# A change to a kernel

A Trainium2 kernel in raw Bass. Each change is traced through the code before it is run; then its result is given, and at the end why.

## The inputs

The reference program's inputs, by name, type and shape:

~~~text
x: float32 [6250, 256]
src: int32 [100000]
dst: int32 [100000]
edge_attr_64: float32 [100000, 64]
edge_weight: float32 [100000]
L0_gnn_ln_g: float32 [256]
L0_gnn_ln_b: float32 [256]
L0_gnn_Wq: float32 [256, 256]
L0_gnn_bq: float32 [256]
L0_gnn_Wk: float32 [256, 256]
L0_gnn_bk: float32 [256]
L0_gnn_Wv: float32 [256, 256]
L0_gnn_bv: float32 [256]
L0_gnn_Wo: float32 [256, 256]
L0_gnn_bo: float32 [256]
L0_gnn_Wdk: float32 [256, 64]
L0_gnn_bdk: float32 [256]
L0_gnn_Wdv: float32 [256, 64]
L0_gnn_bdv: float32 [256]
L0_ffn_Wr: float32 [256, 8]
L0_ffn_br: float32 [8]
L0_ffn_ln_g: float32 [8, 256]
L0_ffn_ln_b: float32 [8, 256]
L0_ffn_W1: float32 [8, 256, 1024]
L0_ffn_b1: float32 [8, 1024]
L0_ffn_W2: float32 [8, 1024, 256]
L0_ffn_b2: float32 [8, 256]
~~~

## The kernel

This version passes the check below. Parts that the changes do not touch are left out, as marked.

~~~python
import math
from contextlib import ExitStack
import concourse.bass as bass
from concourse import mybir
P = 128
N = 6250
E = 100000
D = 256
R = 64
NE = 8
HID = 1024
DC = D // P
KC = HID // P
NT = -(-N // P)
# ... lines 15 to 28 left out
MAX_IT = MAX_ITEMS // ITEMS_IT
FULL = ET // P
REST = ET - FULL * P
# ... lines 32 to 37 stand in the diff
BF16 = mybir.dt.bfloat16
F32R = mybir.dt.float32r
ALU = mybir.AluOpType
ACT = mybir.ActivationFunctionType
AX = mybir.AxisListType.X
def ds(start, size):
    return bass.ds(start, size)
def over_tiles(eng, count, body):
    for t in range(2):
        body(t, t, 0, False)
    with eng.Fori(1, count // 2) as i:
# ... lines 49 to 52 left out
def over_sevens(eng, body):
    for u in range(7):
        body(u, u, 0)
    with eng.Fori(1, NT // 7) as i:
        for u in range(7):
            body(7 * i + u, u, i)
def slot_free(eng, sem, n, per=1):
    if not (isinstance(n, int) and n == 0):
        eng.wait_ge(sem, n * per)
class Chain:
    def __init__(self, eng, sem):
        self.eng, self.sem, self.n = eng, sem, 0
    def __call__(self, ins):
        self.n += 1
        ins.then_inc(self.sem, 1)
        self.eng.wait_ge(self.sem, self.n)
def build_program(nc, a, out):
    ctx = ExitStack()
    with ctx:
        def dram(name, shape, dt=F32):
            return nc.dram_tensor(name, shape, dt, kind="Internal").ap()
        kv_table = dram("kv_table", [NT * P, 2 * D])
        res_table = dram("res_table", [NT * P, D])
        range_rows = dram("range_rows", [2, (FULL + 1) * P])
# ... lines 77 to 84 stand in the diff
            return in_use[-1]
        def next_phase():
            nc.clear_and_free_semaphores(in_use)
            in_use.clear()
            nc.all_engine_barrier()
        def outer(name, shape, dt=F32):
            return ctx.enter_context(nc.sbuf_tensor(name, shape, dt))
        ident = outer("ident", [P, P])
        iota_free = outer("iota_free", [P, P])
        iota_part = outer("iota_part", [P, 1])
        ones = outer("ones", [P, P])
        n_run = outer("n_run", [P, 2], I32)
        stats = outer("stats", [P, NT, 6])
        ln_s = outer("ln_s", [P, 8, NT])
        slot_i = outer("slot_i", [P, NT, 2], I32)
        w_top = outer("w_top", [P, NT, 2])
        expert_i = outer("expert_i", [1, SGS + 1], I32)
        bounds = outer("bounds", [1, NE + 2], I32)
        agg_room, q_room = ExitStack(), ExitStack()
        agg = agg_room.enter_context(nc.sbuf_tensor("agg", [P, NT * D], F32))[:, :]
        q_hi = q_room.enter_context(nc.sbuf_tensor("q_hi", [P, NT * D], F32R, side="right"))[:, :]
        q_lo = q_room.enter_context(nc.sbuf_tensor("q_lo", [P, NT * D], F32R, side="right"))[:, :]
        mean, var, rstd, rstd2, bias_r, bias_s, tmp_a, tmp_b = (ln_s[:, k, :] for k in range(8))
        def norm_scales(dve, act_sem, chain, sqrt_sem, step):
# ... lines 109 to 117 left out
            chain(dve.tensor_tensor(tmp_a, ev, od, ALU.subtract))
# ... lines 119 to 129 left out
            refine(rstd2, tmp_a)
            chain(dve.tensor_tensor(rstd2, rstd2, rstd, ALU.mult))
            chain(dve.scalar_tensor_tensor(out=bias_r, in0=mean, scalar=-1.0, in1=rstd, op0=ALU.mult, op1=ALU.mult))
            chain(dve.scalar_tensor_tensor(out=bias_s, in0=mean, scalar=-1.0, in1=rstd2, op0=ALU.mult, op1=ALU.mult))
# ... lines 134 to 137 left out
        with ExitStack() as s1:
            def sb(name, shape, dt=F32):
                return s1.enter_context(nc.sbuf_tensor(name, shape, dt))
            def ps(name, shape):
                return s1.enter_context(nc.psum_tensor(name, shape, F32))
# ... lines 143 to 185 left out
            block = s1.enter_context(nc.Block())
            G = NT // 7
            x_rows = a["x"].rearrange("(t p) d -> p t d", p=P)
            @block.sync
            def _(sp):
                for k in range(7):
                    sp.dma_start(xt[:, k * G:(k + 1) * G, :], x_rows[:, k * G:(k + 1) * G, :]).then_inc(s_x[k], 16)
                sp.dma_start(wqkv[:, :, :], a["wqkv_t"].rearrange("(c p) n -> p c n", p=P)).then_inc(s_w, 16)
                sp.dma_start(g_col[:, :], a["gnn_g"]).then_inc(s_w, 16)
                sp.dma_start(b_col[:, :], a["gnn_b"]).then_inc(s_w, 16)
                sp.dma_start(bias_in[:, :], a["bqkv"]).then_inc(s_bin, 16)
                def store(t, s, n, last):
                    sp.wait_ge(evacuated[s], 2 * (n + 1))
                    sp.dma_start(kv_table[ds(t * P, P), :], kv_out[:, s, :]).then_inc(kv_stored[s], 16)
                over_tiles(sp, NT, store)
                sp.wait_ge(kv_stored[0], 16 * (NT // 2 + 1))
                sp.wait_ge(kv_stored[1], 16 * (NT // 2))
            @block.gpsimd
            def _(pool):
                c = Chain(pool, s_const)
                c(pool.memset(ones[:, :], 1.0))
                c(pool.affine_select(out=ident[:, :], in_=ones[:, :], compare_op=ALU.is_equal, fill=0.0, base=0,
                                     pattern=[[-1, P]], channel_multiplier=1))
                c(pool.iota(iota_free[:, :], pattern=[[1, P]], base=0, channel_multiplier=0,
                            allow_small_or_imprecise_dtypes=True))
                c(pool.iota(iota_part[:, :], pattern=[[0, 1]], base=0, channel_multiplier=1,
                            allow_small_or_imprecise_dtypes=True))
# ... lines 213 to 223 left out
            def _(act):
                norm_roots(act, s_root, s_var)
                act.wait_ge(s_scales, 1)
                def normalise(t, s, n, last):
# ... lines 228 to 231 left out
                    act.activation(agg[:, ds(t * D, D)], agg[:, ds(t * D, D)], ACT.Identity,
                                   scale=tmp_a[:, ds(t, 1)], bias=bias_r[:, ds(t, 1)]).then_inc(res_made, 1)
                def round_turned(s, n):
# ... lines 235 to 238 left out
                    act.activation(turned_hi[:, s, :], tp[:, s, 0:D], ACT.Copy).then_inc(rounded[s], 1)
# ... lines 240 to 254 left out
            def _(dve):
# ... lines 256 to 279 left out
                def copy(s, n):
                    slot_free(dve, projected[s], n)
                    dve.wait_ge(rounded[s], n + 1)
                    dve.tensor_tensor(turned_lo[:, s, :], tp[:, s, 0:D], turned_hi[:, s, :].bitcast(F32),
                                      ALU.subtract).then_inc(copied[s], 1)
# ... lines 285 to 297 left out
            def _(pe):
# ... lines 299 to 329 left out
        with ExitStack() as s2:
            def sb(name, shape, dt=F32):
                return s2.enter_context(nc.sbuf_tensor(name, shape, dt))
# ... lines 333 to 391 left out
            def _(sp):
# ... lines 393 to 418 left out
            def _(pool):
                c = Chain(pool, s_pc2)
                pool.iota(iota_row[:, :], pattern=[[1, MAX_IT]], base=0, channel_multiplier=0,
                          allow_small_or_imprecise_dtypes=True).then_inc(s_iota, 1)
                pool.iota(j_col[:, :], pattern=[[0, 1]], base=-CH, channel_multiplier=1,
                          allow_small_or_imprecise_dtypes=True).then_inc(s_iota, 1)
                c(pool.memset(agg, 0.0))
                pool.wait_ge(s_count, 1)
                chunks = pool.value_load(n_run[0:1, 1:2], min_val=1, max_val=MAX_CH)
                with pool.Fori(0, chunks) as k:
                    pool.wait_ge(tiles_known, k + 1)
                    pool.sem_inc(gate_p, 1)
                    for row, name in ((src_g, "src"), (dst_g, "dst"), (ew_g, "edge_weight")):
                        pool.indirect_dma_start(row[0:CH, :], None, a[name],
                                                bass.IndirectOffsetOnAxis(ap=tab_i[0:CH, 0:1], axis=0)) \
                            .then_inc(gathered, 16)
            @block.vector
            def _(dve):
# ... lines 437 to 482 left out
                LINKS = 18
                with dve.Fori(0, chunks) as k:
                    done = 0
                    def link(ins):
                        nonlocal done
                        done += 1
                        ins.then_inc(s_link, 1)
                        dve.wait_ge(s_link, k * LINKS + done)
# ... lines 491 to 527 left out
                    for m in range(3):
                        ins = dve.tensor_copy(meta_out[:, :, m, :],
                                              meta_ps[:, m, 0:CH].rearrange("p (h u) -> p h u", u=U))
                    ins.then_inc(meta_copied, 1)
            @block.scalar
            def _(act):
                act.wait_ge(s_count, 1)
                chunks = act.value_load(n_run[0:1, 1:2], min_val=1, max_val=MAX_CH)
                with act.Fori(0, chunks) as k:
                    act.wait_ge(turn_ready, k + 1)
                    act.sem_inc(gate_a, 1)
                    act.activation(ew_turn[0:CH, :], ew_turn[0:CH, :], ACT.Sin, scale=-2.0 * math.pi,
                                   bias=half_pi[0:CH, 0:1]).then_inc(sin_made, 1)
            @block.tensor
            def _(pe):
                pe.wait_ge(s_spread, 1)
                pe.matmul(meta_ps[:, 0, 0:3 * P], ones[:, :], spread[:, :, :].rearrange("p m b -> p (m b)"),
                          start=True, stop=True).then_inc(s_by_block, 1)
                pe.wait_ge(s_count, 1)
                chunks = pe.value_load(n_run[0:1, 1:2], min_val=1, max_val=MAX_CH)
                with pe.Fori(0, chunks) as k:
                    pe.wait_ge(metas_made, 3 * k + 3)
                    for m in range(3):
                        mm = pe.transpose(meta_ps[:, m, 0:CH], metas[0:CH, m, :], ident[0:CH, 0:CH])
                    mm.then_inc(metas_turned, 1)
        next_phase()
        with ExitStack() as s3:
            def sb(name, shape, dt=F32):
                return s3.enter_context(nc.sbuf_tensor(name, shape, dt))
            def ps(name, shape):
                return s3.enter_context(nc.psum_tensor(name, shape, F32))
# ... lines 559 to 627 left out
            def done(eng, sems, at):
# ... lines 629 to 644 left out
            def _(sp):
# ... lines 646 to 648 left out
                def half_step(h, half):
# ... lines 650 to 658 left out
                    for p in range(PAIRS):
                        if p % 2 == 0:
                            group_done(sp, turned, half - 1, p // 2)
                            sp.dma_start(rel_in[:, p // 2, :],
                                         rel_rows[ds(half * U + 2 * p, 4), :].rearrange("u e -> (u e)")
                                         .unsqueeze(0).to_broadcast([P, 4 * P])).then_inc(rel_landed[p // 2], 16)
# ... lines 665 to 677 left out
            def _(pool):
                pool.wait_ge(s_w_parts, 4)
                pool.sem_inc(gate_pool, 1)
                pool.tensor_scalar(neg_part[:, :], iota_part[:, :], -1.0, None, ALU.mult).then_inc(s_npart, 1)
# ... lines 682 to 704 left out
            def _(act):
                act.wait_ge(s_wd, 48)
                act.activation(w_hi[:, :], w_in, ACT.Copy).then_inc(s_w_hi, 1)
                act.activation(b_hi.bitcast(F32R), b_in, ACT.Copy).then_inc(s_w_hi, 1)
# ... lines 709 to 717 left out
                def one_hots_t(half, g):
# ... lines 719 to 727 left out
                    act.activation(onehot_t[:, g, :], distance, ACT.Relu, bias=1.0,
                                   scale=-1.0).then_inc(onehot_t_made[g], 1)
# ... lines 730 to 756 left out
            def _(pe):
# ... lines 758 to 803 left out
            def _(dve):
                dve.wait_ge(s_w_hi, 2)
                dve.tensor_copy(ones_r[:, :], ones[0:2, :]).then_inc(s_w_parts, 1)
                dve.tensor_tensor(w_lo[:, :], w_in, w_hi[:, :].bitcast(F32), ALU.subtract).then_inc(s_w_parts, 1)
# ... lines 808 to 825 left out
                def one_hots(at):
                    h, half, p = at
                    if exists(half):
                        done(dve, factor_made, at)
                        done(dve, sum_made, before(h, half, p, 3))
                        for k in range(2):
                            ins = dve.tensor_scalar(onehot[:, p % 3, k, :], iota_free[:, :],
                                                    meta_in[:, h, 0, 2 * p + k:2 * p + k + 1],
                                                    factor[:, p % 3, k:k + 1], ALU.is_equal, ALU.mult)
                        ins.then_inc(onehot_made[p % 3], 1)
                def logits(h, half, p):
                    done(dve, q_made, (h, half, p))
                    done(dve, kv_made, (h, half, p))
                    for k in range(2):
                        kd = kv_in[:, 2 * p + k, 0:D]
                        ins = dve.tensor_tensor_reduce(kd, kd, q_ps[:, k, :], 1.0, 0.0, ALU.mult, ALU.add,
                                                       logit[:, p % 3, k:k + 1])
                    ins.then_inc(logit_made[p % 3], 1)
                def add(at):
                    h, half, p = at
                    if exists(half):
# ... lines 847 to 851 left out
                        done(dve, added, before(h, half, p, 1))
# ... lines 853 to 867 left out
        q_room.close()
        qx = ctx.enter_context(nc.sbuf_tensor("qx", [P, NT * D], F32, side="right"))[:, :]
        next_phase()
        with ExitStack() as s4:
            def sb(name, shape, dt=F32):
                return s4.enter_context(nc.sbuf_tensor(name, shape, dt))
            def ps(name, shape):
                return s4.enter_context(nc.psum_tensor(name, shape, F32))
# ... lines 876 to 896 left out
            block = s4.enter_context(nc.Block())
            G = NT // 7
            @block.sync
            def _(sp):
                sp.dma_start(wo[:, :, :], a["wo_t"].rearrange("(c p) n -> p c n", p=P)).then_inc(wo_landed, 16)
                sp.dma_start(bo[:, :], a["bo"].to_broadcast([P, D])).then_inc(bo_landed, 16)
                for k in range(7):
                    sp.dma_start(qx[:, k * G * D:(k + 1) * G * D].rearrange("p (t d) -> p t d", d=D),
                                 res_table[k * G * P:(k + 1) * G * P, :].rearrange("(t p) d -> p t d", p=P)) \
                        .then_inc(res_landed[k], 16)
            @block.gpsimd
            def _(pool):
                pool.wait_ge(bo_landed, 16)
                for k in range(7):
                    pool.wait_ge(res_landed[k], 16)
                    pool.sem_inc(gate4p, 1)
                    with pool.Fori(k * G, (k + 1) * G) as t:
                        pool.tensor_tensor(qx[:, ds(t * D, D)], qx[:, ds(t * D, D)], bo[:, :], ALU.add) \
                            .then_inc(res_biased, 1)
            @block.scalar
            def _(act):
                def stage(t, s, n, last):
                    slot_free(act, turned4[s], n)
                    act.sem_inc(gate4, 1)
                    act.activation(agg_in[:, s, :], agg[:, ds(t * D, D)], ACT.Copy).then_inc(staged[s], 1)
                over_tiles(act, NT, stage)
                norm_roots(act, s_root4, s_var4)
            @block.tensor
            def _(pe):
                pe.wait_ge(wo_landed, 16)
                def transposes(s, n):
                    slot_free(pe, copied4[s], n)
# ... lines 929 to 932 left out
                def product(t, s, n, last):
                    if not last:
                        transposes(1 - s, n + s)
                    slot_free(pe, x2_made[s], n)
# ... lines 937 to 944 left out
            def _(dve):
                c = Chain(dve, s_c4)
                def copy(s, n):
                    slot_free(dve, prod_made[s], n)
                    dve.wait_ge(turned4[s], n + 1)
                    dve.tensor_copy(agg_t[:, s, :], tp[:, s, 0:D]).then_inc(copied4[s], 1)
                def add(t, s, n, last):
# ... lines 952 to 955 left out
                    dve.tensor_tensor(qx[:, ds(t * D, D)], qx[:, ds(t * D, D)], prod[:, s, 0:D], ALU.add) \
                        .then_inc(x2_made[s], 1)
                    dve.wait_ge(x2_made[s], n + 1)
                    dve.bn_stats(stats[:, ds(t, 1), :].rearrange("p a b -> p (a b)"), qx[:, ds(t * D, D)]) \
                        .then_inc(stats_made, 1)
                copy(0, 0)
                over_tiles(dve, NT, add)
                dve.wait_ge(stats_made, NT)
# ... lines 964 to 975 stand in the diff
            z_t = sb("z_t", [P, 2, D])
            tri = sb("tri", [P, P])
# ... lines 978 to 983 stand in the diff
            work = sb("work", [P, NT, NE])
            cum = sb("cum", [P, NE, NT])
            cmp = sb("cmp", [P, NE, NT])
            over = sb("over", [1, SGS + 1, NE - 1])
# ... lines 988 to 992 left out
            base = sb("base", [P, NE])
            slot_f = sb("slot_f", [P, NT, 2])
            expert_f = sb("expert_f", [1, SGS + 1])
# ... lines 996 to 1001 left out
            filled = named("filled")
# ... lines 1003 to 1012 left out
            const5 = named("const5")
            s_c5 = named("s_c5")
            block = s5.enter_context(nc.Block())
            @block.sync
            def _(sp):
                sp.dma_start(wr[:, :, :], a["wr"].rearrange("(c p) e -> p c e", p=P)).then_inc(wr_landed, 16)
                sp.dma_start(br[:, :], a["br"].to_broadcast([P, NE])).then_inc(wr_landed, 16)
                sp.wait_ge(zero_made, 1)
# ... lines 1021 to 1031 stand in the diff
                c = Chain(pool, const5)
                c(pool.affine_select(out=tri[:, :], in_=ones[:, :], compare_op=ALU.is_gt, fill=0.0, base=0,
                                     pattern=[[1, P]], channel_multiplier=-1))
                c(pool.iota(down[:, :], pattern=[[-1, NE]], base=NE, channel_multiplier=0,
                            allow_small_or_imprecise_dtypes=True))
# ... lines 1037 to 1042 stand in the diff
                def norm(t, s, n, last):
                    slot_free(act, turned5[s], n)
                    act.sem_inc(gate5, 1)
                    act.activation(z[:, s, :], qx[:, ds(t * D, D)], ACT.Identity, scale=rstd[:, ds(t, 1)],
                                   bias=bias_r[:, ds(t, 1)]).then_inc(z_made[s], 1)
                over_tiles(act, NT, norm)
                act.wait_ge(gap_made, 1)
                act.activation(m2[:, :], m2[:, :], ACT.Exp).then_inc(exp_made, 1)
            @block.tensor
            def _(pe):
                pe.wait_ge(wr_landed, 32)
                def transposes(s, n):
                    slot_free(pe, copied5[s], n)
                    pe.wait_ge(z_made[s], n + 1)
                    for k in range(DC):
                        mm = pe.transpose(tp[:, s, k * P:(k + 1) * P], z[:, s, k * P:(k + 1) * P], ident[:, :])
                    mm.then_inc(turned5[s], 1)
                def logits(t, s, n, last):
                    if not last:
                        transposes(1 - s, n + s)
                    pe.wait_ge(copied5[s], n + 1)
                    o = lg_ps[:, ds(t * NE, NE)]
                    for k in range(DC):
                        mm = pe.matmul(o, z_t[:, s, k * P:(k + 1) * P], wr[:, k, :], start=(k == 0),
                                       stop=(k == DC - 1))
                    mm.then_inc(lg_made[s], 1)
# ... lines 1069 to 1075 stand in the diff
            @block.vector
            def _(dve):
                c = Chain(dve, s_c5)
                def copy(t, s, n, last):
                    slot_free(dve, lg_made[s], n)
                    dve.wait_ge(turned5[s], n + 1)
                    dve.tensor_copy(z_t[:, s, :], tp[:, s, 0:D]).then_inc(copied5[s], 1)
# ... lines 1083 to 1089 stand in the diff
                down_b = down[:, :].unsqueeze(1).to_broadcast([P, NT, NE])
                def wide(v):
                    return v[:, :].unsqueeze(2).to_broadcast([P, NT, NE])
                def best(m, hot):
                    c(dve.tensor_reduce(m[:, :], lg[:, :, :], AX, ALU.max))
                    c(dve.tensor_tensor(work[:, :, :], lg[:, :, :], wide(m), ALU.is_ge))
# ... lines 1096 to 1098 left out
                best(m1, hot1)
                c(dve.scalar_tensor_tensor(out=lg[:, :, :], in0=hot1[:, :, :], scalar=-3.0e38, in1=lg[:, :, :],
                                           op0=ALU.mult, op1=ALU.add))
                best(m2, hot2)
                c(dve.tensor_tensor(work[:, :, :], hot1[:, :, :], hot2[:, :, :], ALU.add))
                dve.sem_inc(hot_made, 1)
                c(dve.tensor_tensor(m2[:, :], m2[:, :], m1[:, :], ALU.subtract))
                dve.sem_inc(gap_made, 1)
                dve.wait_ge(exp_made, 1)
# ... lines 1108 to 1113 stand in the diff
                    c(dve.tensor_tensor_scan(cum[:, e, :], ones[:, 0:NT], tot[:, :, e], 0.0, ALU.mult, ALU.add))
                c(dve.tensor_tensor(cmp[:, :, :], cum[:, :, NT - 1:NT].to_broadcast([P, NE, NT]),
                                    rows[:, :].unsqueeze(1).to_broadcast([P, NE, NT]), ALU.is_gt))
# ... lines 1117 to 1119 left out
                c(dve.tensor_tensor(base[:, :], end[:, :], n_groups[:, :], ALU.subtract))
                c(dve.tensor_scalar(base[:, :], base[:, :], float(G256), None, ALU.mult))
                c(dve.tensor_tensor(work[:, :, :], cum[:, :, :].rearrange("p e t -> p t e"), tot, ALU.subtract))
                c(dve.tensor_tensor(work[:, :, :], work[:, :, :],
                                    rank[:, 0:NT * NE].rearrange("p (t e) -> p t e", e=NE), ALU.add))
                c(dve.tensor_tensor(work[:, :, :], work[:, :, :],
                                    base[:, :].unsqueeze(1).to_broadcast([P, NT, NE]), ALU.add))
                for k, hot in enumerate((hot1, hot2)):
                    c(dve.tensor_tensor(hot[:, :, :], hot[:, :, :], work[:, :, :], ALU.mult))
                    c(dve.tensor_reduce(slot_f[:, :, k], hot[:, :, :], AX, ALU.add))
                c(dve.tensor_copy(slot_i[:, :, :], slot_f[:, :, :]))
                c(dve.tensor_tensor(over[:, :, :], numbers[0:1, :].unsqueeze(2).to_broadcast([1, SGS + 1, NE - 1]),
                                    end[0:1, 0:NE - 1].unsqueeze(1).to_broadcast([1, SGS + 1, NE - 1]), ALU.is_ge))
# ... lines 1133 to 1136 left out
                c(dve.tensor_copy(bounds[:, :], bounds_f[:, :]))
        next_phase()
        raw_room = ctx.enter_context(ExitStack())
        def late(name, shape, dt=F32):
            return raw_room.enter_context(nc.sbuf_tensor(name, shape, dt))
# ... lines 1142 to 1148 left out
        def load_weights(eng, e, landed):
            for m, name in enumerate(("w1", "w2")):
                eng.dma_start(raw[m][:, :].rearrange("p (c n) -> p c n", c=(DC, KC)[m]),
                              a[name][ds(e, 1)].rearrange("a (c p) n -> p (a c) n", p=P)).then_inc(landed, 16)
        def flat_parts(s):
# ... lines 1154 to 1169 stand in the diff
                    sp.dma_start(tile, a[name]).then_inc(small_landed, 16)
                sp.dma_start(b2_rows[:, :], a["b2"].to_broadcast([P, NE * D])).then_inc(small_landed, 16)
                for e in range(2):
# ... lines 1173 to 1179 stand in the diff
                for e in range(2):
                    dve.wait_ge(first_landed, 32 * e + 32)
                    for m, (hi, lo) in enumerate(flat_parts(e)):
                        c(dve.tensor_copy(hi, raw[m][:, :]))
                        c(dve.tensor_tensor(lo, raw[m][:, :], hi.bitcast(F32), ALU.subtract))
            @block.scalar
            def _(act):
# ... lines 1187 to 1201 stand in the diff
                                                xn[:, s, :], None).then_inc(scattered[s], 16)
                over_sevens(pool, scatter)
                for s in range(7):
                    pool.wait_ge(scattered[s], 32 * (NT // 7))
        next_phase()
        with ExitStack() as s7:
            def sb(name, shape, dt=F32):
# ... lines 1209 to 1215 stand in the diff
            h = sb("h", [P, KC, G256])
            h_hi = sb("h_hi", [P, KC, G256], F32R)
            h_lo = sb("h_lo", [P, KC, G256], F32R)
            y = sb("y", [P, 2, D])
            warm = sb("warm", [P, 1])
            xt_ps = ps("xt_ps", [P, DC, G256])
            h_ps = ps("h_ps", [P, KC, G256])
            y_ps = ps("y_ps", [P, 2, 512])
            BANKS = KC // 2
            raw_landed = named("raw_landed")
            weights_split = named("weights_split")
# ... lines 1227 to 1232 left out
            gelu_made = named("gelu_made")
            h_rounded = named("h_rounded")
# ... lines 1235 to 1241 stand in the diff
            def groups(eng):
                return eng.value_load(bounds[0:1, NE + 1:NE + 2], min_val=1, max_val=SGS)
            def expert(eng, g):
                return eng.value_load(expert_i[0:1, ds(g, 1)], min_val=0, max_val=NE - 1)
# ... lines 1246 to 1291 stand in the diff
                def turn(g):
                    pe.wait_ge(xs_landed, 16 * g + 16)
                    for k in range(2):
                        for c in range(DC):
                            mm = pe.transpose(xt_ps[:, c, k * P:(k + 1) * P], xs[:, k, c * P:(c + 1) * P], ident[:, :])
                    mm.then_inc(x_turned, 1)
                def layer1(g, s):
                    pe.wait_ge(x_split, g + 1)
                    for j in range(KC):
# ... lines 1301 to 1304 left out
                        for i, (w, x, c) in enumerate(parts):
# ... lines 1306 to 1309 left out
                def layer2(g, s):
                    pe.wait_ge(y_taken, g + 1)
                    for j in range(KC):
# ... lines 1313 to 1315 left out
                        for k in range(2):
                            for i, (x, w) in enumerate(parts):
                                mm = pe.matmul(y_ps[:, k, 0:D], x[:, j, k * P:(k + 1) * P], w[:, j, :],
                                               start=(j == 0 and i == 0), stop=(j == KC - 1 and i == 2))
                    mm.then_inc(y_made, 1)
                turn(0)
                with pe.Fori(0, NE // 2) as pair:
                    for s in range(2):
                        e = 2 * pair + s
                        pe.wait_ge(weights_split, 4 * e + 4)
                        pe.sem_inc(gate7p, 1)
                        first = pe.value_load(bounds[0:1, ds(e + 1, 1)], min_val=0, max_val=SGS)
                        end = pe.value_load(bounds[0:1, ds(e + 2, 1)], min_val=0, max_val=SGS)
                        with pe.Fori(first, end) as g:
# ... lines 1330 to 1332 left out
            def _(act):
                def round_x(g):
                    act.wait_ge(xe_made, DC * g + DC)
                    act.sem_inc(gate7a, 1)
                    act.activation(x_hi[:, :, :], xe[:, :, :], ACT.Copy).then_inc(x_rounded, 1)
# ... lines 1338 to 1340 left out
                with act.Fori(0, n) as g:
                    e = expert(act, g)
                    act.wait_ge(y_made, g + 1)
                    act.sem_inc(gate7a, 1)
                    for b in range(BANKS):
# ... lines 1346 to 1352 left out
                        act.activation(h_hi[:, 2 * b:2 * b + 2, :], h[:, 2 * b:2 * b + 2, :], ACT.Copy) \
                            .then_inc(h_rounded, 1)
                    round_x(g + 1)
# ... lines 1356 to 1361 stand in the diff
                        dve.tensor_scalar(xe[:, c, :], xt_ps[:, c, :], gains[:, ds(e * DC + c, 1)],
                                          offs[:, ds(e * DC + c, 1)], ALU.mult, ALU.add).then_inc(xe_made, 1)
                def split_x(g):
# ... lines 1365 to 1446 stand in the diff
    import numpy as np
    import concourse.bacc as bacc
    from concourse.bass_utils import run_bass_kernel_spmd
    def padded(v, rows, fill=0):
        v = np.asarray(v)
        return np.concatenate([v, np.full((rows - v.shape[0],) + v.shape[1:], fill, v.dtype)])
# ... lines 1453 to 1488 left out
~~~

## The check

Each version is built for the chip and then run in the instruction-level simulator with its race detector on. The run must end, and the outputs must be finite and agree with the reference within bounds. A version can fail by a data race, a semaphore race, a deadlock, NaN or inf, wrong values, a read of memory that it has not written, or a refusal by the build. The simulator fills memory that was never written with NaN and refuses most reads of bytes that still belong to an earlier tile.

## Change 1, to the kernel above

~~~diff
--- before.py
+++ after.py
@@ -32,6 +32,8 @@
 G256 = 2 * P
 SGS = (2 * NT * P + NE * G256) // G256
 ZERO_FILLS = -(-2 * (SGS + 2) // 7)
+XW = D + 16
+DUMP = NT * P
 assert NT % 7 == 0
 F32 = mybir.dt.float32
 I32 = mybir.dt.int32
@@ -77,8 +79,8 @@
         meta_cols = dram("meta_cols", [MAX_ITEMS // U, P, 3 * U])
         rel_rows = dram("rel_rows", [MAX_ITEMS, P], BF16)
         item_tab = dram("item_tab", [2, MAX_ITEMS], I32)
-        slot_x = dram("slot_x", [(SGS + 2) * G256, D])
-        slot_y = dram("slot_y", [SGS * G256, D])
+        slot_x = dram("slot_x", [(SGS + 2) * G256, XW])
+        acc = dram("acc", [NT * P + 2 * P, D])
         in_use = []
         def named(name):
             in_use.append(nc.alloc_semaphore(name))
@@ -964,12 +966,13 @@
                 norm_scales(dve, s_root4, c, s_var4, 0)
         next_phase()
         agg_room.close()
+        tags = ctx.enter_context(nc.sbuf_tensor("tags", [P, NT, XW - D], F32))
         with ExitStack() as s5:
             def sb(name, shape, dt=F32):
                 return s5.enter_context(nc.sbuf_tensor(name, shape, dt))
             def ps(name, shape):
                 return s5.enter_context(nc.psum_tensor(name, shape, F32))
-            zero = sb("zero", [P, 7 * D])
+            zero = sb("zero", [P, 7 * XW])
             wr = sb("wr_sb", [P, DC, NE])
             br = sb("br_sb", [P, NE])
             z = sb("z", [P, 2, D])
@@ -978,6 +981,7 @@
             down = sb("down", [P, NE])
             rows = sb("rows", [P, NT])
             numbers = sb("numbers", [P, SGS + 1])
+            ids = sb("ids", [P, NT])
             lg = sb("lg", [P, NT, NE])
             hot1 = sb("hot1", [P, NT, NE])
             hot2 = sb("hot2", [P, NT, NE])
@@ -1021,11 +1025,8 @@
                 for k in range(ZERO_FILLS):
                     n = min(7, 2 * (SGS + 2) - 7 * k)
                     sp.dma_start(slot_x[7 * k * P:(7 * k + n) * P, :].rearrange("(p r) d -> p (r d)", p=P),
-                                 zero[:, 0:n * D]).then_inc(filled, 16)
-                for k in range(NT, SGS):
-                    sp.dma_start(slot_y[k * G256:(k + 1) * G256, :].rearrange("(p r) d -> p (r d)", p=P),
-                                 zero[:, 0:2 * D]).then_inc(filled, 16)
-                sp.wait_ge(filled, 16 * (ZERO_FILLS + SGS - NT))
+                                 zero[:, 0:n * XW]).then_inc(filled, 16)
+                sp.wait_ge(filled, 16 * ZERO_FILLS)
             @block.gpsimd
             def _(pool):
                 pool.memset(zero[:, :], 0.0).then_inc(zero_made, 1)
@@ -1037,6 +1038,8 @@
                 c(pool.iota(rows[:, :], pattern=[[G256, NT]], base=0, channel_multiplier=0,
                             allow_small_or_imprecise_dtypes=True))
                 c(pool.iota(numbers[:, :], pattern=[[1, SGS + 1]], base=0, channel_multiplier=0,
+                            allow_small_or_imprecise_dtypes=True))
+                c(pool.iota(ids[:, :], pattern=[[P, NT]], base=0, channel_multiplier=1,
                             allow_small_or_imprecise_dtypes=True))
             @block.scalar
             def _(act):
@@ -1069,7 +1072,7 @@
                 transposes(0, 0)
                 over_tiles(pe, NT, logits)
                 pe.wait_ge(hot_made, 1)
-                pe.wait_ge(const5, 4)
+                pe.wait_ge(const5, 5)
                 both = work[:, :, :].rearrange("p t e -> p (t e)")
                 pe.matmul(rank[:, 0:NT * NE], tri[:, :], both, start=True, stop=True)
                 pe.matmul(total[:, 0:NT * NE], ones[:, :], both, start=True, stop=True).then_inc(ranks_made, 1)
@@ -1083,7 +1086,7 @@
                 over_tiles(dve, NT, copy)
                 dve.wait_ge(lg_made[0], NT // 2 + 1)
                 dve.wait_ge(lg_made[1], NT // 2)
-                dve.wait_ge(const5, 4)
+                dve.wait_ge(const5, 5)
                 dve.wait_ge(wr_landed, 32)
                 c(dve.tensor_tensor(lg[:, :, :], lg_ps[:, 0:NT * NE].rearrange("p (t e) -> p t e", e=NE),
                                     br[:, :].unsqueeze(1).to_broadcast([P, NT, NE]), ALU.add))
@@ -1108,6 +1111,13 @@
                 c(dve.tensor_scalar(m1[:, :], m2[:, :], 1.0, None, ALU.add))
                 c(dve.reciprocal(w_top[:, :, 0], m1[:, :]))
                 c(dve.tensor_tensor(w_top[:, :, 1], m2[:, :], w_top[:, :, 0], ALU.mult))
+                c(dve.memset(tags[:, :, :], 0.0))
+                c(dve.tensor_copy(tags[:, :, NE], ids[:, :]))
+                c(dve.tensor_tensor(tags[:, :, 0:NE], hot1[:, :, :],
+                                    w_top[:, :, 0:1].to_broadcast([P, NT, NE]), ALU.mult))
+                c(dve.tensor_tensor(lg[:, :, :], hot2[:, :, :],
+                                    w_top[:, :, 1:2].to_broadcast([P, NT, NE]), ALU.mult))
+                c(dve.tensor_tensor(tags[:, :, 0:NE], tags[:, :, 0:NE], lg[:, :, :], ALU.add))
                 dve.wait_ge(ranks_made, 1)
                 tot = total[:, 0:NT * NE].rearrange("p (t e) -> p t e", e=NE)
                 for e in range(NE):
@@ -1154,16 +1164,18 @@
             return [[v[:, :, :].rearrange("p c n -> p (c n)") for v in pair]
                     for pair in ((w1_hi[s], w1_lo[s]), (w2_hi[s], w2_lo[s]))]
         with ExitStack() as s6:
-            xn = s6.enter_context(nc.sbuf_tensor("xn", [P, 7, D], F32))
+            xn = s6.enter_context(nc.sbuf_tensor("xn", [P, 7, XW], F32))
             slot_s = s6.enter_context(nc.sbuf_tensor("slot_s", [P, 7, 2], I32))
             xn_made = [named(f"xn_made{k}") for k in range(7)]
             scattered = [named(f"scattered{k}") for k in range(7)]
             first_landed = named("first_landed")
             small_landed = named("small_landed")
             first_split = named("first_split")
+            out_set = named("out_set")
             gate6a = named("gate6a")
             gate6p = named("gate6p")
             block = s6.enter_context(nc.Block())
+            G = NT // 7
             @block.sync
             def _(sp):
                 for tile, name in ((gains[:, :], "ffn_g"), (offs[:, :], "ffn_b"), (b1_cols[:, :], "b1")):
@@ -1173,7 +1185,12 @@
                     if e:
                         sp.wait_ge(first_split, 4)
                     load_weights(sp, e, first_landed)
+                for k in range(7):
+                    sp.dma_start(acc[k * G * P:(k + 1) * G * P, :].rearrange("(t p) d -> p t d", p=P),
+                                 qx[:, k * G * D:(k + 1) * G * D].rearrange("p (t d) -> p t d", d=D)) \
+                        .then_inc(out_set, 16)
                 sp.wait_ge(small_landed, 64)
+                sp.wait_ge(out_set, 16 * 7)
             @block.vector
             def _(dve):
                 c = Chain(dve, first_split)
@@ -1187,15 +1204,17 @@
                 def norm(t, s, n):
                     slot_free(act, scattered[s], n, 32)
                     act.sem_inc(gate6a, 1)
-                    act.activation(xn[:, s, :], qx[:, ds(t * D, D)], ACT.Identity, scale=rstd2[:, ds(t, 1)],
+                    act.activation(xn[:, s, 0:D], qx[:, ds(t * D, D)], ACT.Identity, scale=rstd2[:, ds(t, 1)],
                                    bias=bias_s[:, ds(t, 1)]).then_inc(xn_made[s], 1)
+                    act.activation(xn[:, s, D:XW], tags[:, ds(t, 1), :].rearrange("p a k -> p (a k)"), ACT.Copy) \
+                        .then_inc(xn_made[s], 1)
                     act.activation(slot_s[:, s, :], slot_i[:, ds(t, 1), :].rearrange("p a k -> p (a k)"), ACT.Copy) \
                         .then_inc(xn_made[s], 1)
                 over_sevens(act, norm)
             @block.gpsimd
             def _(pool):
                 def scatter(t, s, n):
-                    pool.wait_ge(xn_made[s], 2 * n + 2)
+                    pool.wait_ge(xn_made[s], 3 * n + 3)
                     pool.sem_inc(gate6p, 1)
                     for k in range(2):
                         pool.indirect_dma_start(slot_x, bass.IndirectOffsetOnAxis(ap=slot_s[:, s, k:k + 1], axis=0),
@@ -1209,7 +1228,14 @@
                 return s7.enter_context(nc.sbuf_tensor(name, shape, dt))
             def ps(name, shape):
                 return s7.enter_context(nc.psum_tensor(name, shape, F32))
-            xs = sb("xs", [P, 2, D])
+            xs = sb("xs", [P, 2, XW])
+            raw_tags = sb("raw_tags", [P, 2, XW - D])
+            gate_of = sb("gate_of", [P, 2])
+            row_of = sb("row_of", [P, 2])
+            live = sb("live", [P, 2])
+            dump = sb("dump", [P, 2])
+            row_i = sb("row_i", [P, 2], I32)
+            weighed = sb("weighed", [P, 2, D])
             xe = sb("xe", [P, DC, G256])
             x_hi = sb("x_hi", [P, DC, G256], F32R)
             x_lo = sb("x_lo", [P, DC, G256], F32R)
@@ -1235,7 +1261,11 @@
             h_split = named("h_split")
             y_made = named("y_made")
             y_taken = named("y_taken")
-            y_stored = named("y_stored")
+            y_added = named("y_added")
+            out_stored = named("out_stored")
+            tags_taken = named("tags_taken")
+            y_weighed = named("y_weighed")
+            s_link7 = named("s_link7")
             gate7p, gate7a, gate7w = named("gate7p"), named("gate7a"), named("gate7w")
             gate7d, gate7s = named("gate7d"), named("gate7s")
             block = s7.enter_context(nc.Block())
@@ -1246,46 +1276,58 @@
             @block.gpsimd
             def _(pool):
                 pool.sem_inc(weights_split, 8)
+                def bound(i):
+                    return pool.value_load(bounds[0:1, i:i + 1], min_val=0, max_val=SGS)
                 def split(e, s):
-                    freed = pool.value_load(bounds[0:1, ds(e, 1)], min_val=0, max_val=SGS)
-                    pool.wait_ge(weights_split, 4 * e)
-                    pool.sem_inc(gate7w, 1)
-                    load_weights(pool, e, raw_landed)
-                    pool.wait_ge(y_made, freed + 1)
+                    pool.wait_ge(y_made, bound(e) + 1)
                     pool.sem_inc(gate7w, 1)
                     pool.wait_ge(raw_landed, 32 * e - 32)
-                    pool.sem_inc(gate7w, 1)
                     for m, (hi, lo) in enumerate(flat_parts(s)):
                         pool.tensor_copy(hi, raw[m][:, :]).then_inc(weights_split, 1)
                         pool.wait_ge(weights_split, 4 * e + (2 * m + 1))
-                        pool.sem_inc(gate7w, 1)
                         pool.tensor_tensor(lo, raw[m][:, :], hi.bitcast(F32), ALU.subtract) \
                             .then_inc(weights_split, 1)
-                with pool.Fori(1, NE // 2) as k:
-                    for s in range(2):
-                        split(2 * k + s, s)
+                def scatter(e):
+                    with pool.Fori(bound(e + 1), bound(e + 2)) as g:
+                        pool.wait_ge(y_weighed, g + 1)
+                        pool.sem_inc(gate7w, 1)
+                        for k in range(2):
+                            pool.indirect_dma_start(acc, bass.IndirectOffsetOnAxis(ap=row_i[:, k:k + 1], axis=0),
+                                                    weighed[:, k, :], None, compute_op=ALU.add) \
+                                .then_inc(y_added, 16)
+                load_weights(pool, 2, raw_landed)
+                scatter(0)
+                for e in range(2, NE):
+                    split(e, e % 2)
+                    if e + 1 < NE:
+                        pool.wait_ge(weights_split, 4 * e + 4)
+                        load_weights(pool, e + 1, raw_landed)
+                    scatter(e - 1)
+                scatter(NE - 1)
             @block.sync
             def _(sp):
-                sp.sem_inc(y_stored, 16)
                 def load(g):
                     sp.dma_start(xs[:, :, :], slot_x[ds(g * G256, G256), :].rearrange("(k p) d -> p k d", p=P)) \
                         .then_inc(xs_landed, 16)
                 load(0)
                 sp.wait_ge(x_turned, 1)
+                sp.wait_ge(tags_taken, 1)
                 load(1)
                 n = groups(sp)
                 with sp.Fori(0, n) as g:
                     sp.wait_ge(x_turned, g + 2)
                     sp.sem_inc(gate7s, 1)
+                    sp.wait_ge(tags_taken, g + 2)
+                    sp.sem_inc(gate7s, 1)
                     load(g + 2)
-                    sp.wait_ge(y_taken, g + 2)
-                    sp.sem_inc(gate7s, 1)
-                    sp.dma_start(slot_y[ds(g * G256, G256), :].rearrange("(k p) d -> p k d", p=P), y[:, :, :]) \
-                        .then_inc(y_stored, 16)
-                sp.wait_ge(y_stored, 16 * n + 16)
-                sp.sem_inc(gate7s, 1)
                 sp.wait_ge(xs_landed, 16 * n + 32)
                 sp.sem_inc(gate7s, 1)
+                sp.wait_ge(y_added, 32 * n)
+                sp.sem_inc(gate7s, 1)
+                for k in range(7):
+                    rows = slice(k * (NT // 7) * P, (k + 1) * (NT // 7) * P)
+                    sp.dma_start(out[rows, :], acc[rows, :]).then_inc(out_stored, 16)
+                sp.wait_ge(out_stored, 16 * 7)
             @block.tensor
             def _(pe):
                 pe.sem_inc(y_made, 1)
@@ -1356,6 +1398,15 @@
             @block.vector
             def _(dve):
                 dve.sem_inc(y_taken, 1)
+                links = Chain(dve, s_link7)
+                LINKS = 6
+                def take_tags():
+                    dve.tensor_copy(raw_tags[:, :, :], xs[:, :, D:XW]).then_inc(tags_taken, 1)
+                for k in range(2):
+                    links(dve.tensor_scalar(dump[:, k:k + 1], iota_part[:, :], float(DUMP + k * P), None, ALU.add))
+                def read_tags(link, e):
+                    link(dve.tensor_copy(gate_of[:, :].unsqueeze(2), raw_tags[:, :, ds(e, 1)]))
+                    link(dve.tensor_tensor(row_of[:, :], raw_tags[:, :, NE], dump[:, :], ALU.subtract))
                 def norm_x(g, e):
                     dve.wait_ge(x_turned, g + 1)
                     for c in range(DC):
@@ -1365,82 +1416,48 @@
                     dve.wait_ge(x_rounded, g + 1)
                     dve.tensor_tensor(x_lo[:, :, :], xe[:, :, :], x_hi[:, :, :].bitcast(F32), ALU.subtract) \
                         .then_inc(x_split, 1)
-                norm_x(0, expert(dve, 0))
+                first_expert = expert(dve, 0)
+                norm_x(0, first_expert)
+                take_tags()
+                dve.wait_ge(tags_taken, 1)
+                read_tags(links, first_expert)
                 split_x(0)
                 n = groups(dve)
-                with dve.Fori(0, n) as g:
+                def group(g):
                     following = expert(dve, g + 1)
+                    done = 0
+                    def link(ins):
+                        nonlocal done
+                        done += 1
+                        ins.then_inc(s_link7, 1)
+                        dve.wait_ge(s_link7, g * LINKS + (links.n + done))
                     for b in range(BANKS):
                         if b == 2:
                             norm_x(g + 1, following)
+                            take_tags()
                         dve.wait_ge(h_rounded, BANKS * g + (b + 1))
                         dve.tensor_tensor(h_lo[:, 2 * b:2 * b + 2, :], h[:, 2 * b:2 * b + 2, :],
                                           h_hi[:, 2 * b:2 * b + 2, :].bitcast(F32), ALU.subtract) \
                             .then_inc(h_split, 1)
                     split_x(g + 1)
                     e = expert(dve, g)
-                    dve.wait_ge(y_stored, 16 * g + 16)
                     dve.wait_ge(y_made, g + 2)
                     dve.tensor_tensor(y[:, :, :], y_ps[:, :, 0:D],
                                       b2_rows[:, ds(e * D, D)].unsqueeze(1).to_broadcast([P, 2, D]), ALU.add) \
                         .then_inc(y_taken, 1)
-        next_phase()
-        raw_room.close()
-        with ExitStack() as s8:
-            yg = s8.enter_context(nc.sbuf_tensor("yg", [P, 7, 2, D], F32))
-            o = s8.enter_context(nc.sbuf_tensor("o", [P, 7, D], F32))
-            half_o = s8.enter_context(nc.sbuf_tensor("half_o", [P, 7, D], F32))
-            slot_g = s8.enter_context(nc.sbuf_tensor("slot_g", [P, 7, 2], I32))
-            slots_ready = [named(f"slots_ready{k}") for k in range(7)]
-            y_back = [[named(f"y_back{k}{j}") for j in range(2)] for k in range(7)]
-            halved = [named(f"halved{k}") for k in range(7)]
-            o_made = [named(f"o_made{k}") for k in range(7)]
-            o_stored = [named(f"o_stored{k}") for k in range(7)]
-            gate8a = named("gate8a")
-            gate8p = named("gate8p")
-            block = s8.enter_context(nc.Block())
-            @block.scalar
-            def _(act):
-                def fix_slots(t, s, n):
+                    slot_free(dve, y_added, g, 32)
+                    link(dve.scalar_tensor_tensor(out=live[:, :], in0=gate_of[:, :], scalar=0.0, in1=row_of[:, :],
+                                                  op0=ALU.is_gt, op1=ALU.mult))
+                    link(dve.tensor_tensor(row_i[:, :], live[:, :], dump[:, :], ALU.add))
+                    dve.wait_ge(y_taken, g + 2)
                     for k in range(2):
-                        slot_free(act, y_back[s][k], n, 16)
-                    act.sem_inc(gate8a, 1)
-                    act.activation(slot_g[:, s, :], slot_i[:, ds(t, 1), :].rearrange("p a k -> p (a k)"), ACT.Copy) \
-                        .then_inc(slots_ready[s], 1)
-                over_sevens(act, fix_slots)
-            @block.gpsimd
-            def _(pool):
-                def gather(t, s, n):
-                    slot_free(pool, o_made[s], n)
-                    pool.sem_inc(gate8p, 1)
-                    pool.wait_ge(slots_ready[s], n + 1)
-                    pool.sem_inc(gate8p, 1)
-                    for k in range(2):
-                        pool.indirect_dma_start(yg[:, s, k, :], None, slot_y,
-                                                bass.IndirectOffsetOnAxis(ap=slot_g[:, s, k:k + 1], axis=0)) \
-                            .then_inc(y_back[s][k], 16)
-                over_sevens(pool, gather)
-            @block.vector
-            def _(dve):
-                def combine(t, s, n):
-                    slot_free(dve, o_stored[s], n, 16)
-                    for k, (src_t, dst_t, made) in enumerate(((qx[:, ds(t * D, D)], half_o[:, s, :], halved[s]),
-                                                              (half_o[:, s, :], o[:, s, :], o_made[s]))):
-                        dve.wait_ge(y_back[s][k], 16 * n + 16)
-                        dve.scalar_tensor_tensor(out=dst_t, in0=yg[:, s, k, :],
-                                                 scalar=w_top[:, ds(t, 1), k:k + 1].rearrange("p a k -> p (a k)"),
-                                                 in1=src_t, op0=ALU.mult, op1=ALU.add).then_inc(made, 1)
-                        if k == 0:
-                            dve.wait_ge(halved[s], n + 1)
-                over_sevens(dve, combine)
-            @block.sync
-            def _(sp):
-                def store(t, s, n):
-                    sp.wait_ge(o_made[s], n + 1)
-                    sp.dma_start(out[ds(t * P, P), :], o[:, s, :]).then_inc(o_stored[s], 16)
-                over_sevens(sp, store)
-                for s in range(7):
-                    sp.wait_ge(o_stored[s], 16 * (NT // 7))
+                        link(dve.tensor_scalar(weighed[:, k, :], y[:, k, :], gate_of[:, k:k + 1], None, ALU.mult))
+                    dve.sem_inc(y_weighed, 1)
+                    read_tags(link, following)
+                    assert done == LINKS
+                group(0)
+                with dve.Fori(1, n) as g:
+                    group(g)
 def kernel(x, src, dst, edge_attr_64, edge_weight, L0_gnn_ln_g, L0_gnn_ln_b, L0_gnn_Wq, L0_gnn_bq, L0_gnn_Wk,
            L0_gnn_bk, L0_gnn_Wv, L0_gnn_bv, L0_gnn_Wo, L0_gnn_bo, L0_gnn_Wdk, L0_gnn_bdk, L0_gnn_Wdv, L0_gnn_bdv,
            L0_ffn_Wr, L0_ffn_br, L0_ffn_ln_g, L0_ffn_ln_b, L0_ffn_W1, L0_ffn_b1, L0_ffn_W2, L0_ffn_b2):
~~~

### Trace

1. Hunks in order.
- Constants: XW = 272, DUMP = 6272.
- DRAM: `slot_x` widened to 272 columns; `slot_y` gone; `acc` is [6528, 256].
- Phase 5: `tags` [P,49,16], `ids`, a wider `zero`, `slot_y` fills removed, `const5` 4 to 5, five DVE links writing tags.
- Phase 6: `xn` widened, `xn_made` 3 per trip, `acc` set from `qx` under `out_set`.
- Phase 7: `xs` widened; tag tiles, `weighed`, `row_i`; semaphores `y_added`, `out_stored`, `tags_taken`, `y_weighed`, `s_link7`. Pool is unrolled by expert with accumulating scatters, SP copies `acc` to `out`, DVE gets `group`.
- Phase 8 is removed.

2. Phase 5 counts. Pool's chain holds tri, down, rows, numbers and ids, five links, and both `dve.wait_ge(const5, 5)` and the PE wait ask for 5. `filled` receives ZERO_FILLS increments of 16 and the wait asks for `16 * ZERO_FILLS`. With SGS = (12544 + 2048)/256 = 57, slot_x has 59*256 rows, or 118 blocks of 128, filled in 17 DMAs. The last has n = 118 - 112 = 6. The counts agree.

3. Tag values. `memset(tags)` covers all 16 columns, column 8 gets ids = 128t + p, and columns 0..7 get hot1*w1 + hot2*w2. Is `lg` still needed when it becomes scratch? The second `best` has already run, and none of the printed later lines uses `lg`. PE reads `work` for the ranks, and the new links do not write it. hot1 and hot2 are scaled by slots only after the tags are made. Every link waits on the previous one. Values are sound.

4. Phase 6. Does `xn` hold 272 written columns before the scatter? ACT writes 0:D, D:XW and slot_s, three increments; Pool waits `3 * n + 3`: 3 on trip 0, 21 on the last (n = 6). Rewriting waits on `scattered` at 32n. SP reads qx, which is only read in this phase, and waits `out_set` at 112. Thus `acc` rows 0..6271 are written before phase 7.

5. Space. Tags add 3136 bytes per partition. The visible phase 7 tiles come to roughly qx 50176, split weights 65536, raw 16384, h tiles 24576, x tiles 6144, b2 8192, and xs, y and weighed 6272, plus small tiles. That is about 186 KiB or less against the 208 KiB usable, so growth is far from the limit.

6. `xs` has one buffer. DVE's `take_tags` in group g follows `dve.wait_ge(x_turned, g + 2)`, so group g+1 has landed. SP's `load(g + 2)` waits x_turned g+2 and tags_taken g+2. tags_taken is 1 after the prologue and 2 during group 0, so load(2) needs 2. Last trip n-1: load(n+1), matched by `xs_landed` at 16n + 32. No overwrite occurs early.

7. Does `read_tags` in a group see the new `raw_tags`? There is no wait on tags_taken there. The Trainium skill's VectorE page warns that a DRAIN does not protect a same-engine read after write, but a semaphore does. Between copy and read stand link instructions with waits on later DVE completions, such as `link(... row_i ...)`, and that queue is strict FIFO; `h_split`, `x_split` and four completed links lie in between. The read is behind a completed later instruction.

8. `s_link7` arithmetic: two dump links plus two read_tags give links.n = 4. Group 0 waits 5..10; g = 1 waits 11..16; a middle trip g = 25 waits 155..160. The six links are live, row_i, two weighed, two read_tags. The assertion holds.

9. DVE to Pool. `slot_free(dve, y_added, g, 32)` precedes the writes of live, row_i and weighed. `dve.sem_inc(y_weighed, 1)` follows completed links. Pool waits g+1. Group 1's DVE writes need 32, which only both full scatters of group 0 supply. All of group g-1's accumulates are therefore complete before group g's begin. `y` is read after `wait_ge(y_taken, g + 2)`, with the counter starting at 1.

10. Can the two scatters of one group meet on an acc row? They run unordered, and the DMA page warns that concurrent accumulates lose additions. All rows of a group belong to one expert, a token has two different experts, so live rows are distinct. Dead rows go to 6272 + 128k + p, distinct over k and p. Disjoint rows leave no race inside the group.

11. Weights. Pool loads 2, then `split(2)` waits y_made at bounds[2]+1, the end of expert 0, and raw_landed 32. It increments weights_split from 8 to 12; the load of 3 waits 12. For e = 7: raw_landed 192 equals six loads of 32. y_made at bounds[e]+1 frees slot e%2.

12. Deadlock. scatter(0) needs expert 0's groups, whose weights exist. split(2) needs expert 0's y_made, already given. PE may work on expert 1 while DVE holds at y_added until scatter(1) starts; scatter(1) needs only split(2) and the load of expert 3 issued. split(3) needs expert 1 complete, and scatter(1) has drained it. For an empty expert the bounds stay monotone. No cycle appears. Parts of the PE loop are left out, but they are not altered.

13. Final copy: `sp.wait_ge(y_added, 32 * n)` precedes reading acc rows 0..6271 in seven pieces of 896, and `out_stored` waits 112. The order is complete.

14. Who writes the dump rows of acc before the first accumulate? A zero-filled slot_x row has gate 0, so live = 0 and row_i = dump, 6272..6527. `acc` is declared with NT*P + 2*P rows, but the only earlier write is `acc[k * G * P:(k + 1) * G * P, :]` for k = 0..6, with G = 7, ending at row 6271. The DMA page of the Trainium skill says an accumulate reads its destination and writes it later. So `compute_op=ALU.add` to row 6272+ reads bytes nobody wrote. The added value is y*0 = 0, and 0 plus the NaN fill stays NaN.

15. Is that reached? Each expert's last group is padded unless its count is a multiple of 256, so a padded group is practically sure, probably in expert 0. The name `acc` is new and the whole diff shows no other writer. The removed `slot_y` tail fill had no counterpart made for these rows. The NaN stays in rows never copied to `out`, so outputs would be correct; the failure rests on the simulator noticing the accumulate's read.

16. Weighing: synchronisation, counts, space and index uniqueness close. The one fault is the read-modify-write of acc rows 6272..6527, unwritten before the first padded group's scatter. The forecast is a failure there as a read of never-written memory, with NaN on the way as its other face. Some chance of passing remains, should the simulator not examine the destination of an accumulating DMA.

Verdict before the run: it reads memory that it has not written, or goes out of bounds (chance of passing: 45 in 100).

### Result

The version passed the check. It also gave the right result on a Trainium2 chip.

## Why change 1 passed

A near version failed with a data race:

~~~text
RaceCondition: Single-core race (core 0)
READ(acc) without proper synchronization with prior op WRITE(acc) that updates y_added to 240, but this READ only waited on y_added >= 224 since its last clear or decrement (1411 increments before that are not counted). Both are SDMA packets (numbered per (queue, engine) ring, over the whole run, in the order their producers registered them): prior is packet #1002 on SWDGE queue 0 (qPoolDynamic) engine 8; current is packet #1003 on SWDGE queue 0 (qPoolDynamic) engine 8: same ring (engine 8), but no packet from #1002 up to (not including) #1003 carries DMB, and a bit on the later packet itself  [cut]
[cut]
~~~

From that version to this one:

~~~diff
--- before.py
+++ after.py
@@ -81,5 +81,5 @@
         item_tab = dram("item_tab", [2, MAX_ITEMS], I32)
         slot_x = dram("slot_x", [(SGS + 2) * G256, XW])
-        acc = dram("acc", [NT * P + P, D])
+        acc = dram("acc", [NT * P + 2 * P, D])
         in_use = []
         def named(name):
@@ -1234,5 +1234,5 @@
             row_of = sb("row_of", [P, 2])
             live = sb("live", [P, 2])
-            dump = sb("dump", [P, 1])
+            dump = sb("dump", [P, 2])
             row_i = sb("row_i", [P, 2], I32)
             weighed = sb("weighed", [P, 2, D])
@@ -1403,8 +1403,9 @@
                 def take_tags():
                     dve.tensor_copy(raw_tags[:, :, :], xs[:, :, D:XW]).then_inc(tags_taken, 1)
-                links(dve.tensor_scalar(dump[:, :], iota_part[:, :], float(DUMP), None, ALU.add))
+                for k in range(2):
+                    links(dve.tensor_scalar(dump[:, k:k + 1], iota_part[:, :], float(DUMP + k * P), None, ALU.add))
                 def read_tags(link, e):
                     link(dve.tensor_copy(gate_of[:, :].unsqueeze(2), raw_tags[:, :, ds(e, 1)]))
-                    link(dve.tensor_scalar(row_of[:, :], raw_tags[:, :, NE], dump[:, 0:1], None, ALU.subtract))
+                    link(dve.tensor_tensor(row_of[:, :], raw_tags[:, :, NE], dump[:, :], ALU.subtract))
                 def norm_x(g, e):
                     dve.wait_ge(x_turned, g + 1)
@@ -1448,5 +1449,5 @@
                     link(dve.scalar_tensor_tensor(out=live[:, :], in0=gate_of[:, :], scalar=0.0, in1=row_of[:, :],
                                                   op0=ALU.is_gt, op1=ALU.mult))
-                    link(dve.tensor_scalar(row_i[:, :], live[:, :], dump[:, 0:1], None, ALU.add))
+                    link(dve.tensor_tensor(row_i[:, :], live[:, :], dump[:, :], ALU.add))
                     dve.wait_ge(y_taken, g + 2)
                     for k in range(2):
~~~

The weakest place is the pair of accumulating scatters that Pool issues for one group with no wait between them. They stay apart only if their rows differ.

Live rows differ, because a group serves one expert and a token's two choices are different experts. Padded slots have gate 0, so `live` is 0 and `row_i` equals `dump`. The line `float(DUMP + k * P)` sends k = 0 to rows 6272..6399 and k = 1 to 6400..6527, inside `acc` with `NT * P + 2 * P` rows.

In the near version `dump` was `[P, 1]`, so where both of its slots were padded, partition p of both scatters named row 6272 + p. The message fits: the wait value 224 is 7 * 32, which `slot_free(dve, y_added, g, 32)` supplies at g = 7, and the WRITE to 240 is that group's first scatter. The READ is likely the second scatter's accumulate, in the next packet of the same ring.

The deciding rule is in the Trainium skill's DMA page and the message: an accumulate reads and later writes its destination, and sharing a ring does not order two of them. Across groups, the `y_added` wait, passed on by `y_weighed`, orders reuse of the dump rows.

The trace in hindsight. The forecast was wrong. Step 16 went wrong. The facts it drew from step 14 hold: the only earlier write, `acc[k * G * P:(k + 1) * G * P, :]`, ends at row 6271, and padded slots accumulate into 6272..6527. Step 16 then forecast that the simulator refuses such a read, or that a NaN there counts as a failure, and kept only some chance of passing. The run passed with those rows unwritten, so that inference was false for these `acc` rows.

The printed code pointed the other way: `sp.dma_start(out[rows, :], acc[rows, :])` copies seven pieces of 896 rows, up to 6271, and nothing else reads the dump rows except later accumulates. Step 15 itself noted that the outputs would be correct and that the failure rested on the simulator noticing the read, and step 16 still ranked it first. The chip run also gave the right result.

Step 10 had already closed the real risk, by showing the dead rows distinct over k and p, and step 9 the reuse across groups. The other recounted numbers stand.

To carry over. When one buffer collects padded rows through several accumulating scatters in flight, check that each scatter has its own dump rows and that reuse waits for completion. Here the unwritten dump rows in DRAM did no harm: only accumulates read them, the run did not refuse that, and nothing carries their values to a result.
